# Causal multi-head attention, layer norm and a gated feed-forward with packed weights

A Trainium2 kernel in raw Bass, and a series of changes to it. Each change is traced through the code, then its result is given.

The kernel first runs causal attention over 8 batches of 512 tokens, in 16 slots per batch, with the heads pipelined across the engines by fixed lags. It then adds the residual, normalises, and writes the result x1 plain and transposed to DRAM. The second phase sweeps 1024 tokens at a time over 16 weight groups: the vector engine unpacks 4-bit weights, the scalar and pool engines split operands into high and low parts, and the tensor engine forms the gate and up blocks from seven products each. The gate passes through a tanh-form GELU, is multiplied by the up block, goes through the down product and is added to x1 in `acc`, which is normalised and stored. The order between engines, and most of the order within the vector engine, comes from hand-counted semaphores: `t_free` for the transpose banks, `w_made` and `w_high` for weights, `prod_done` for products, and `chain` counts for the four parts of `hid`.

## The inputs

The reference program's inputs, by name, type and shape:

~~~text
L0_attn_hidden_states: float32 [8, 512, 512]
L0_attn_w_qkv: float32 [1536, 512]
L0_attn_w_o: float32 [512, 512]
L0_ffn_gate_W_packed: int32 [4096, 256]
L0_ffn_gate_scales: float32 [4096, 16]
L0_ffn_up_W_packed: int32 [4096, 256]
L0_ffn_up_scales: float32 [4096, 16]
L0_ffn_down_W_packed: int32 [512, 2048]
L0_ffn_down_scales: float32 [512, 128]
~~~

## The kernel

This version passes the check below. Parts that the changes do not touch are left out, as marked.

~~~python
import concourse.bass as bass
from concourse import mybir
F32 = mybir.dt.float32
F32R = mybir.dt.float32r
I32 = mybir.dt.int32
F16 = mybir.dt.float16
ALU = mybir.AluOpType
ACT = mybir.ActivationFunctionType
P = 128
BATCH, SEQ, HID = 8, 512, 512
HEADS = 16
HD = HID // HEADS
MLP = 4096
EPS = 1e-5
SCALE = float(HD) ** -0.5
KC = HID // P
TT = SEQ // P
GROUPS = HEADS // 4
TOK = BATCH * SEQ
MASKED = -1e30
PCOL = [0, 128, 384, 768]
TCOL = [0, 512, 896, 1280]
PW = 1280
TW = 1408
FULL_RATE = 256
STORED_CREDIT = 16
class Plan:
    def __init__(self, nc):
        self.nc, self.at, self.where = nc, (nc.sbuf_base + 63) // 64 * 64, {}
# ... lines 30 to 38 left out
def wait_apart(eng, passed, semaphore, value):
    eng.wait_ge(semaphore, value)
    eng.sem_inc(passed, 1)
def f32(ap):
    return ap.bitcast(F32)
def attention_phase(nc, bank, xT_dram, x_dram, wqkvT, woT, tri, ident_dram, x1_dram, x1T_dram, qk_dram):
# ... lines 45 to 79 left out
    sem = lambda name: nc.alloc_semaphore("a_" + name)
# ... lines 81 to 99 left out
    LAG_EXP, LAG_NORM, LAG_T, LAG_PV, LAG_PAIR, LAG_SPLIT = 1, 2, 3, 4, 6, 9
    def head_in(b, s, lag, cur, prev):
        if s >= lag:
            return (b * HEADS + (s - lag), s - lag) if cur and s - lag < HEADS else None
        return (b * HEADS - (lag - s), s - lag + HEADS) if prev else None
    def pair_in(b, s, cur, prev):
        if s % 2:
            return None
        if s >= LAG_PAIR:
            return (b * 8 + (s - LAG_PAIR) // 2, (s - LAG_PAIR) // 2) if cur else None
        return (b * 8 - (LAG_PAIR - s) // 2, 8 - (LAG_PAIR - s) // 2) if prev else None
    def group_in(b, s, cur, prev):
        if s % 4 != 1:
            return None
        if s >= LAG_SPLIT:
            return (b * GROUPS + (s - LAG_SPLIT) // 4, (s - LAG_SPLIT) // 4) if cur else None
        return (b * GROUPS - (LAG_SPLIT - s) // 4, GROUPS - (LAG_SPLIT - s) // 4) if prev else None
    OUT_SLOT = 6
    NEXT_SLOT = OUT_SLOT + TT
# ... lines 119 to 136 left out
    def split_after(todo, s, k):
        return [work for i, work in enumerate(todo.get(s, ())) if (i + 1) * TT // len(todo[s]) == k + 1]
    def uses_before(slot, cur, prev, nxt):
        return sum(len(v) for s, v in projections(cur, prev, nxt).items() if s < slot)
    PRE = 8
    def use_base(b, cur, prev):
        if not prev:
            return PRE
        return b * 20 + 4 if cur else BATCH * 20 + 4 - 8
    def high_base(b):
        return b * 16 + PRE
    NORM_SLOT = 10
    NORM_STEPS = [(10, 2), (10, 3), (11, 1), (11, 2)]
    X1T_SLOTS = {11: (0, 1), 14: (2, 3)}
    def t_use(b, s, k, cur, prev):
        if not prev:
            return (s - LAG_T) * TT + k
        return b * 68 - 16 + s * TT + k + (4 if s > 14 else 2 if s > 11 else 0)
    def x1T_use(b, t, cur):
        return b * 68 - 16 + ((48, 49, 62, 63)[t] if cur else 12 + t)
    CREDIT = 2
    def batches(eng, body):
        body(0, True, False, True)
        with eng.Fori(1, BATCH - 1) as b:
            body(b, True, True, True)
        body(BATCH - 1, True, True, False)
        body(BATCH, False, True, False)
    SLOTS = HEADS
    block = nc.Block()
    with block as block:
        @block.sync
        def _(sp):
            def load_x(b, c):
                if c >= 2:
                    sp.wait_ge(x_split, b * KC + (c - 1))
                sp.dma_start(xs[:, c % 2, :], xT_dram[c * P:(c + 1) * P, bass.ts(b, SEQ)]).then_inc(x_loaded[c % 2], 16)
            def write_qk(use, which, c):
                sp.wait_ge(proj_free, use + 3)
                sp.dma_start(qk_dram[c % 2, which], qk_stage[:]).then_inc(qk_written, 16)
            def read_first_stack(c, written):
                wait_apart(sp, passed, qk_written, written * 16)
                read_stack(0, c)
            def read_stack(which, c):
                for j in range(4):
                    part = j % 2 if which == 0 else j // 2
                    src = qk_dram[c % 2, which][:, part, :].rearrange("(g p) t -> p g t", g=4)
                    sp.dma_start(f32((q_st, k_st)[which][32 * j:32 * j + 32, c % 2, :, :]),
                                 src).then_inc(stack_loaded[c % 2], 16)
# ... lines 185 to 236 left out
        def _(pe):
# ... lines 238 to 258 left out
            def scores(b, s, k):
                use = (b * HEADS + s) * TT + k
                pe.wait_ge(s_masked, use + 1)
                g, st = s % 4, s // 4 % 2
                n = max(P * (k + 1), FULL_RATE)
                pe.matmul(s_bank[k % 2][:, 0:n], q_st[:, st, g, k * P:(k + 1) * P], k_st[:, st, g, 0:n],
                          start=True, stop=True).then_inc(s_done, 1)
            def transpose_probs(use, count, h, k):
                if k == 0:
                    pe.wait_ge(norm_done, count * TT + TT)
                pe.wait_ge(t_free, use + 1)
                for i in range(k, TT):
                    last = pe.transpose(t_bank[k % 2][:, (i - k) * P:(i - k + 1) * P],
                                        probs[:, h % 4, PCOL[i] + k * P:PCOL[i] + (k + 1) * P], ident[:])
                last.then_inc(t_done, 1)
            def values(use, h, k):
                pe.wait_ge(t_free, use + 3)
                n = max(SEQ - k * P, FULL_RATE)
                out = o_bank[h // 2 % 2][:, SEQ - n:SEQ]
# ... lines 278 to 282 left out
            def transpose_x1(use, t):
                pe.wait_ge(t_free, use + 1)
                for c in range(KC):
                    first = c // 2 * 256 + c % 2
                    last = pe.transpose(t_bank[t % 2][:, c * P:(c + 1) * P], y[:, t, first:first + 255:2], ident[:])
                last.then_inc(t_done, 1)
# ... lines 289 to 334 left out
        def _(act):
            def copy(out, in_):
                return act.activation(out, in_, ACT.Copy)
            def x_part(b, c):
                act.wait_ge(x_loaded[c % 2], b * 32 + (c // 2 * 16 + 16))
                copy(x_h[:, c, :], xs[:, c % 2, :]).then_inc(x_high, 1)
            def project_high(nth, parity, kind, n, sent):
                act.wait_ge(proj_done, nth + 1)
                if kind in "qk":
                    act.wait_ge(qk_written, sent * 16)
                    copy(qk_stage[:, 0, :].bitcast(F32R), proj_bank[parity][:, :]).then_inc(proj_high, 1)
                else:
                    first = HEADS // 2 if kind == "v_second" else 0
                    v = proj_bank[parity][:, 0:HID // 2].rearrange("p (g e d) -> p e g d", e=2, d=HD)
                    dst = v_pad[:, n, first:first + HEADS // 2, :].rearrange("p (g e) n -> p e g n", e=2)
                    copy(dst[:, 0, :, 0:HD], v[:, 0, :, :])
                    copy(dst[:, 1, :, HD:2 * HD], v[:, 1, :, :]).then_inc(proj_high, 1)
            x_part(0, 0)
            x_part(0, 1)
            for c in range(KC):
                act.wait_ge(w_loaded[c % 2], 32 * (c // 2 + 1))
                copy(w_h[:, c, :], w_stage[:, c % 2, 0:3 * HID]).then_inc(w_high, 1)
                copy(wo_h[:, c, :], w_stage[:, c % 2, 3 * HID:]).then_inc(w_high, 1)
            x_part(0, 2)
            x_part(0, 3)
# ... lines 360 to 363 left out
            def body(b, cur, prev, nxt):
                base, todo = use_base(b, cur, prev), projections(cur, prev, nxt)
                sent = b * 8 + 4
                for s in range(SLOTS):
                    e_head, t_head = head_in(b, s, LAG_EXP, cur, prev), head_in(b, s, LAG_T, cur, prev)
                    v_head, pair = head_in(b, s, LAG_PV, cur, prev), pair_in(b, s, cur, prev)
                    for k in range(TT):
# ... lines 371 to 377 left out
                        if t_head:
                            n = SEQ - k * P
                            act.wait_ge(t_done, t_use(b, s, k, cur, prev) + 1)
                            if v_head:
                                act.wait_ge(pv_done, v_head[0] * TT + (k + 1))
                            copy(pT_h[:, TCOL[k]:TCOL[k] + n], t_bank[k % 2][:, 0:n]).then_inc(t_high, 1)
                        if k == 0 and pair:
                            count, p = pair
                            act.wait_ge(pv_done, count * (2 * TT) + 2 * TT)
                            act.wait_ge(o_free, count + 2)
                            copy(lo_part[:, :], o_bank[p % 2][64:P, :]).then_inc(o_low, 1)
                        if k == 1 and OUT_SLOT <= s < NEXT_SLOT and nxt:
                            if s == OUT_SLOT:
# ... lines 391 to 395 left out
                            if kind == "v_first" and n == 0:
                                act.wait_ge(pv_done, (b * HEADS + 8) * TT)
                            if kind != "out":
                                project_high(base + use, use % 2, kind, n, sent)
                                sent = sent + (kind in "qk")
                    for t in X1T_SLOTS.get(s, ()):
                        if prev:
                            act.wait_ge(t_done, x1T_use(b, t, cur) + 1)
                            act.wait_ge(x1T_stored[t % 2], b * 32 - (32 - t // 2 * 16 - STORED_CREDIT))
                            copy(x1_stage[:, t % 2, 0:256], t_bank[t % 2][:, 0:256]).then_inc(t_high, 1)
                    group = group_in(b, s, cur, prev)
                    if group:
                        count, c = group
                        act.wait_ge(o_free, count * 2 + 4)
                        if c == 0 and prev:
                            act.wait_ge(proj_done, base + uses_before(NEXT_SLOT, cur, prev, nxt))
                        copy(a_h[:, c, :], a_sum[:, :]).then_inc(a_high, 1)
            batches(act, body)
        @block.vector
        def _(dve):
            def low(out, whole, high):
                return dve.tensor_tensor(out, whole, high, ALU.subtract)
# ... lines 418 to 424 left out
            def x_part(b, c):
                dve.wait_ge(x_high, b * KC + (c + 1))
                low(x_l[:, c, :], xs[:, c % 2, :], f32(x_h[:, c, :])).then_inc(x_split, 1)
# ... lines 428 to 450 left out
            def add_residual(b, use, parity, t):
                if t == 0:
                    dve.wait_ge(y_loaded, b * 16)
                dve.wait_ge(proj_done, use + 1)
                dve.tensor_tensor(y[:, t, :], proj_bank[parity][:, :], y[:, t, :], ALU.add).then_inc(proj_free, 1)
                dve.wait_ge(proj_free, use + 3)
                dve.bn_stats(stats[:, t, :], y[:, t, :]).then_inc(y_stat, 1)
                wait_apart(dve, passed, y_stat, b * TT - (TT - 1 - t))
                dve.bn_aggr(mean_var[:, t, :], stats[:, t, :]).then_inc(y_agg, 1)
            def body(b, cur, prev, nxt):
                base, todo = use_base(b, cur, prev), projections(cur, prev, nxt)
                for s in range(SLOTS):
# ... lines 463 to 468 left out
                    for k in range(TT):
                        if cur:
# ... lines 471 to 476 left out
                            dve.tensor_tensor_reduce(
                                probs[:, s % 4, PCOL[k]:PCOL[k] + n], s_bank[k % 2][:, 0:n], mask[:, SEQ - n:SEQ],
                                -SCALE, 3.0e38, ALU.add, ALU.min, neg_max[:, s % 4, k:k + 1]).then_inc(s_masked, 1)
                        if t_head:
                            n = SEQ - k * P
                            dve.wait_ge(t_high, t_use(b, s, k, cur, prev) + 1)
                            low(pT_l[:, TCOL[k]:TCOL[k] + n], t_bank[k % 2][:, 0:n],
                                f32(pT_h[:, TCOL[k]:TCOL[k] + n])).then_inc(t_free, 1)
                        if k == 0 and pair:
                            count, p = pair
# ... lines 487 to 490 left out
                            dve.tensor_tensor(a_sum[r:r + 64, :], o_bank[p % 2][0:64, :], lo_part[:, :],
                                              ALU.add).then_inc(o_free, 1)
                        for kind, n, use, high in split_after(todo, s, k):
                            if kind == "out":
# ... lines 495 to 497 left out
                        if s == NORM_SLOT and k == 1 and prev:
                            dve.wait_ge(pow_done, b)
                            dve.tensor_tensor(newton[:, :], var_eps[:, :], rstd[:, :], ALU.mult).then_inc(newton_step, 1)
                            dve.wait_ge(newton_step, b * 3 - 2)
                            dve.scalar_tensor_tensor(newton[:, :], newton[:, :], -0.5, rstd[:, :], ALU.mult,
                                                     ALU.mult).then_inc(newton_step, 1)
                            dve.wait_ge(newton_step, b * 3 - 1)
                            dve.scalar_tensor_tensor(rstd[:, :], newton[:, :], 1.5, rstd[:, :], ALU.add,
                                                     ALU.mult).then_inc(newton_step, 1)
                        if (s, k) in NORM_STEPS and prev:
                            t = NORM_STEPS.index((s, k))
                            dve.wait_ge(newton_step, b * 3)
                            dve.tensor_scalar(y[:, t, :], y[:, t, :], mean_var[:, t, 0:1], rstd[:, t:t + 1],
                                              ALU.subtract, ALU.mult).then_inc(x1_done, 1)
                    for t in X1T_SLOTS.get(s, ()):
                        if prev:
                            dve.wait_ge(t_high, x1T_use(b, t, cur) + 1)
                            dve.tensor_copy(x1_stage[:, t % 2, 256:], t_bank[t % 2][:, 256:]).then_inc(t_free, 1)
                    if group:
                        count, c = group
                        dve.wait_ge(a_high, count + 1)
                        low(a_l[:, c, :], a_sum[:, :], f32(a_h[:, c, :])).then_inc(a_split, 1)
                    if s == NEXT_SLOT - 1 and prev:
                        dve.wait_ge(y_agg, b * TT)
                        dve.tensor_scalar(var_eps[:, :], mean_var[:, :, 1], EPS, None, ALU.add).then_inc(var_done, 1)
            batches(dve, body)
        @block.gpsimd
        def _(pool):
# ... lines 526 to 528 left out
            def body(b, cur, prev, nxt):
                for s in range(SLOTS):
# ... lines 531 to 534 left out
                    if head:
                        count, h = head
                        wait_apart(pool, passed, inv_done, count + 1)
                        for k in range(TT):
                            p = probs[:, h % 4, PCOL[k]:PCOL[k] + P * (k + 1)]
                            pool.tensor_scalar(p, p, row_inv[:, h % 4, k:k + 1], 1.0, ALU.mult,
                                               ALU.mult).then_inc(norm_done, 1)
                    if OUT_SLOT <= s < NEXT_SLOT and nxt:
                        c = s - OUT_SLOT
# ... lines 544 to 547 left out
TILE = 512
SWEEP = 2 * TILE
NS = TOK // SWEEP
SUB = TILE // P
GW = 256
NG = MLP // GW
QUADS = NS * NG
UNITS = 3
BLOCK = 32
C1, C2 = 0.7978845608028654, 0.044715
A_SLOT = {1: 0, 2: 1, 4: 2, 5: 3, 6: 4, 7: 5, 3: 6}
B_SLOT = {1: 0, 6: 1, 2: 2, 7: 3, 5: 4, 4: 5, 3: 6}
GU_W = 2 * 7 * 2 * P
D_W = 2 * 2 * HID
ORDER = (("g", 1), ("u", 1), ("g", 6), ("g", 2), ("u", 6), ("u", 2), ("g", 7), ("g", 5), ("u", 7), ("u", 5),
         ("g", 4), ("u", 4), ("g", 3), ("u", 3))
CHAIN = ((0, 0), (1, 1), (1, 0), (0, 1))
SPLIT = ((0, 0), (1, 0), (1, 1), (0, 1))
def feed_forward_phase(nc, bank, x1_dram, x1T_dram, packed, scales, w_dram, out_dram):
# ... lines 567 to 599 left out
    sem = lambda name: nc.alloc_semaphore("b_" + name)
    x_loaded, x_summed, x_high, x_split = sem("x_loaded"), sem("x_summed"), sem("x_high"), sem("x_split")
    acc_loaded = [sem("acc_loaded0"), sem("acc_loaded1")]
    unit_loaded = [sem("unit_loaded0"), sem("unit_loaded1")]
    bit_step, w_made, w_summed, w_high, w_split = (
        sem("bit_step"), sem("w_made"), sem("w_summed"), sem("w_high"), sem("w_split"))
    w_stored = [[sem(f"w_stored{u}{n}") for n in range(2)] for u in range(UNITS)]
    w_loaded = [[sem(f"w_loaded{u}{n}") for n in range(2)] for u in range(UNITS)]
    prod_done, down_done = sem("prod_done"), sem("down_done")
    seeded, u2_taken, u3_taken = sem("seeded"), sem("u2_taken"), sem("u3_taken")
    c22_made, e_seeded = sem("c22_made"), sem("e_seeded")
    square_done, poly_done, tanh_done = sem("square_done"), sem("poly_done"), sem("tanh_done")
    gelu_done, hid_done = sem("gelu_done"), sem("hid_done")
    inter_high, inter_split = sem("inter_high"), sem("inter_split")
    d_added = sem("d_added")
    stat_done, agg_done, var_done, pow_done = sem("stat_done"), sem("agg_done"), sem("var_done"), sem("pow_done")
    newton_step, out_made = sem("newton_step"), sem("out_made")
    out_stored = sem("out_stored")
    half_set = sem("half_set")
    def product(j, x, i):
        return 14 * j + ORDER.index((x, i)) + 1
    def pair(j, x):
        return 2 * j + "gu".index(x) + 1
    def chain(j, m, t):
        return 4 * j + CHAIN.index((m, t)) + 1
    def splitted(j, m, t):
        return 4 * j + SPLIT.index((m, t)) + 1
    def down_at(j, t, q):
        return 8 * j + 4 * t + q + 1
    W_PARTS = ((0, GU_W), (GU_W, 2 * GU_W), (2 * GU_W, 2 * GU_W + D_W))
    def slot_of(u, n):
        if u == 2:
            return wd[n][:].rearrange("p a m h -> p (a m h)")
        return (wg, wu)[u][n][:].rearrange("p a i c n -> p (a i c n)")
    def g_of(m, t):
        return (bank_a["g"], bank_e["g"], bank_b["g"], u3["g"])[2 * m + t][:, :]
    def u_of(m, t):
        return (bank_a["u"], bank_e["u"], bank_b["u"], u3["u"])[2 * m + t][:, :]
    block = nc.Block()
    with block as block:
        @block.sync
        def _(sp):
            def load_unit(k):
                j, u = k // UNITS, k % UNITS
                if k >= 2:
                    sp.wait_ge(w_made, 2 * (k - 1))
                loaded, n = unit_loaded[k % 2], k % 2
                if u < 2:
# ... lines 648 to 650 left out
                    for c in range(2):
                        src = scales[u][c * 8:(c + 1) * 8, cols].unsqueeze(1).broadcast_to([8, 16, GW])
                        sp.dma_start(scale[:, n, c * GW:(c + 1) * GW], src).then_inc(loaded, 16)
                else:
                    sp.dma_start(codes[:, n, :], packed[2][j * P:(j + 1) * P, :]).then_inc(loaded, 16)
                    src = scales[2][j * 8:(j + 1) * 8, :].unsqueeze(1).broadcast_to([8, 16, HID])
                    sp.dma_start(scale[:, n, :], src).then_inc(loaded, 32)
            def load_x(st, stage):
                for i, (k, t) in ((0, (0, 0)), (3, (0, 1)), (6, (1, 1)), (2, (1, 0))):
                    tok = st * SWEEP + t * TILE
                    src = x1T_dram.rearrange("(c k p) t -> k p c t", k=2, p=P)[k, :, :, tok:tok + TILE]
                    sp.dma_start(stage[:, i, :, :], src).then_inc(x_loaded, 16)
            def load_acc(st, t):
                tok = st * SWEEP + t * TILE
                src = x1_dram[tok:tok + TILE, :].rearrange("(a p) h -> p a h", p=P)
                sp.dma_start(acc[:, t * SUB:(t + 1) * SUB, :], src).then_inc(acc_loaded[t], 16)
            def store_w(j, u):
                sp.wait_ge(w_split, UNITS * j + u + 1)
                a, b = W_PARTS[u]
                sp.dma_start(w_dram[j, :, a:b], f32(slot_of(u, j % 2))).then_inc(w_stored[u][j % 2], 16)
            def load_w(j, u):
                a, b = W_PARTS[u]
                sp.wait_ge(w_stored[u][j % 2], 16 * (NG // 2))
                sp.dma_start(f32(slot_of(u, j % 2)), w_dram[j % NG, :, a:b]).then_inc(w_loaded[u][j % 2], 16)
            def store_out(st, t):
                sp.wait_ge(out_made, (2 * st + t + 1) * SUB)
                tok = st * SWEEP + t * TILE
                dst = out_dram[tok:tok + TILE, :].rearrange("(a p) h -> p a h", p=P)
                sp.dma_start(dst, out_stage[:, :, :]).then_inc(out_stored, 16)
                if st + 1 < NS:
                    load_acc(st + 1, t)
# ... lines 682 to 690 left out
            for j in range(QUADS):
# ... lines 692 to 707 left out
                if j % NG == NG - 1 and st + 1 < NS:
                    if st == 0:
                        sp.wait_ge(w_split, UNITS * NG)
                    else:
                        sp.wait_ge(x_split, 7 * (st + 1))
# ... lines 713 to 720 left out
        def _(pe):
            def three(out, a, b, start, stop):
                pe.matmul(out, a(0), b(0), start=start, stop=False, skip_group_check=True)
                pe.matmul(out, a(0), b(1), start=False, stop=False, skip_group_check=True)
                return pe.matmul(out, a(1), b(0), start=False, stop=stop, skip_group_check=True)
            def multiply(j, x, i, out, start):
                w = (wg, wu)["gu".index(x)][j % 2]
                st = j // NG
                if i == 1:
                    if j < NG:
                        pe.wait_ge(w_split, UNITS * j + "gu".index(x) + 1)
                    else:
                        pe.wait_ge(w_loaded["gu".index(x)][j % 2], 16 * (j // 2 - NG // 2 + 1))
                if j % NG == 0 and x == "g":
                    pe.wait_ge(x_split, 7 * st + B_SLOT[i] + 1)
# ... lines 736 to 739 left out
            def p1(j, x):
                if j:
                    pe.wait_ge(gelu_done if x == "g" else hid_done, chain(j - 1, 0, 0))
                multiply(j, x, 1, bank_a[x], True)
            def p6(j, x):
                pe.wait_ge(seeded, pair(j, x))
                multiply(j, x, 6, bank_b[x], False)
            def p2(j, x):
                multiply(j, x, 2, bank_a[x], False)
            def p7(j, x):
                pe.wait_ge(u2_taken, pair(j, x))
                multiply(j, x, 7, bank_b[x], False)
            def p5(j, x):
                if j:
                    pe.wait_ge(gelu_done if x == "g" else hid_done, chain(j - 1, 0, 1))
                multiply(j, x, 5, bank_e[x], True)
            def p4(j, x):
                pe.wait_ge(u3_taken, pair(j, x))
                multiply(j, x, 4, bank_b[x], False)
            def p3(j, x):
                pe.wait_ge(e_seeded, pair(j, x))
                multiply(j, x, 3, bank_e[x], False)
            def down(j, n):
# ... lines 763 to 767 left out
                if n == 0:
                    if j < NG:
                        pe.wait_ge(w_split, UNITS * j + 3)
                    else:
                        pe.wait_ge(w_loaded[2][j % 2], 16 * (j // 2 - NG // 2 + 1))
                if 8 * j + n >= 2:
                    pe.wait_ge(d_added, 8 * j + n - 1)
# ... lines 775 to 808 left out
        def _(act):
            def copy(out, in_):
                return act.activation(out, in_, ACT.Copy)
            def x_part(st, i, stage):
                act.wait_ge(x_loaded, 64 * (st + 1))
                if i in (1, 3, 4, 5):
                    act.wait_ge(x_summed, 4 * (st + 1))
                if st:
                    act.wait_ge(prod_done, product(NG * st - 1, "u", {v: k for k, v in B_SLOT.items()}[i]))
                copy(x_h[:, i, :, :], stage[:, i, :, :]).then_inc(x_high, 1)
            def gate_up_high(j, u):
                k = UNITS * j + u
                w = (wg, wu)[u][j % 2]
                act.wait_ge(w_made, 2 * (k + 1))
                if j == 1:
                    act.wait_ge(x_split, 7)
                if j >= 2:
                    act.wait_ge(prod_done, 14 * (j - 1))
                    act.wait_ge(w_stored[u][j % 2], 16 * (j // 2))
                copy(w[:, 0, 0:2, :, :], w32[:, :, :].rearrange("p e (c n) -> p e c n", c=2)[:, :, :, 0:P]).then_inc(w_high, 1)
                copy(w[:, 0, 2, :, :], w32[:, 1, :].rearrange("p (c n) -> p c n", c=2)[:, :, P:GW]).then_inc(w_high, 1)
            def sums_high(j, u):
                w = (wg, wu)[u][j % 2]
                act.wait_ge(w_summed, 4 * (2 * j + u + 1))
                copy(w[:, 0, 3:7, :, :], w_sum[:, :, :, :]).then_inc(w_high, 1)
            def down_high(j):
                act.wait_ge(w_made, 2 * (UNITS * j + 3))
                if j >= 2:
                    act.wait_ge(down_done, 8 * (j - 1))
                    act.wait_ge(w_stored[2][j % 2], 16 * (j // 2))
                copy(wd[j % 2][:, 0, :, :], w32[:, :, :]).then_inc(w_high, 1)
            def seed(j, x):
                act.wait_ge(prod_done, product(j, x, 1))
                if j:
                    act.wait_ge(gelu_done if x == "g" else hid_done, chain(j - 1, 1, 0))
                copy(bank_b[x][:, :], bank_a[x][:, :]).then_inc(seeded, 1)
            def take_u2(j, x):
                act.wait_ge(prod_done, product(j, x, 6))
                if j:
                    act.wait_ge(e_seeded, pair(j - 1, x))
                copy(u2[x][:, :], bank_b[x][:, :]).then_inc(u2_taken, 1)
            def take_u3(j, x):
                act.wait_ge(prod_done, product(j, x, 7))
                if j:
                    act.wait_ge(gelu_done if x == "g" else hid_done, chain(j - 1, 1, 1))
                copy(u3[x][:, :], bank_b[x][:, :]).then_inc(u3_taken, 1)
            def square(j, m, t):
                if (m, t) == (1, 1):
                    act.wait_ge(c22_made, pair(j, "g"))
                else:
                    act.wait_ge(prod_done, product(j, "g", {(0, 0): 2, (1, 0): 4, (0, 1): 3}[m, t]))
                if j:
                    act.wait_ge(inter_split, splitted(j - 1, m, t))
                act.activation(hid[:, 2 * m + t, :], g_of(m, t), ACT.Square, scale=C2 ** 0.5).then_inc(square_done, 1)
            def tanh(j, m, t):
                h = hid[:, 2 * m + t, :]
                act.wait_ge(poly_done, chain(j, m, t))
                act.activation(h, h, ACT.Tanh, scale=C1).then_inc(tanh_done, 1)
            def split_high(j, m, t):
                if j < 0:
                    return
                act.wait_ge(hid_done, chain(j, m, t))
                if j:
                    act.wait_ge(down_done, down_at(j - 1, t, 3))
                copy(inter[0][:, m, t, :], hid[:, 2 * m + t, :]).then_inc(inter_high, 1)
            gate_up_high(0, 0)
            for i in (0, 2, 6):
                x_part(0, i, x_first)
            sums_high(0, 0)
            for i in (4, 1, 3, 5):
                x_part(0, i, x_first)
            gate_up_high(0, 1)
            sums_high(0, 1)
            down_high(0)
            for j in range(QUADS):
                prep, last = j + 1 < NG, j % NG == NG - 1 and j + 1 < QUADS
                st = j // NG
                seed(j, "g")
                seed(j, "u")
                take_u2(j, "g")
                split_high(j - 1, 1, 1)
                square(j, 0, 0)
                take_u2(j, "u")
                split_high(j - 1, 0, 1)
                tanh(j, 0, 0)
                if prep:
                    gate_up_high(j + 1, 0)
                take_u3(j, "g")
                split_high(j, 0, 0)
                take_u3(j, "u")
                square(j, 1, 1)
                tanh(j, 1, 1)
                if prep:
                    sums_high(j + 1, 0)
                if last:
                    x_part(st + 1, 0, x_next)
                    x_part(st + 1, 1, x_next)
                if prep:
                    gate_up_high(j + 1, 1)
                square(j, 1, 0)
                if last:
                    x_part(st + 1, 2, x_next)
                    x_part(st + 1, 3, x_next)
                    x_part(st + 1, 4, x_next)
                tanh(j, 1, 0)
                if prep:
                    sums_high(j + 1, 1)
                split_high(j, 1, 0)
                square(j, 0, 1)
                if last:
                    x_part(st + 1, 5, x_next)
                tanh(j, 0, 1)
                if last:
                    x_part(st + 1, 6, x_next)
                if prep:
                    down_high(j + 1)
            split_high(QUADS - 1, 1, 1)
            split_high(QUADS - 1, 0, 1)
        @block.vector
        def _(dve):
            dve.memset(neg_half[:, :], -0.5).then_inc(half_set, 1)
            def sum_x(st, stage):
                dve.wait_ge(x_loaded, 64 * (st + 1))
                dve.tensor_tensor(stage[:, 4, :, :], stage[:, 3, :, :], stage[:, 0, :, :], ALU.subtract).then_inc(x_summed, 1)
                dve.wait_ge(x_summed, 4 * st + 1)
                dve.tensor_tensor(stage[:, 3, :, :], stage[:, 6, :, :], stage[:, 3, :, :], ALU.subtract).then_inc(x_summed, 1)
                dve.tensor_tensor(stage[:, 1, :, :], stage[:, 6, :, :], stage[:, 4, :, :], ALU.subtract).then_inc(x_summed, 1)
                dve.wait_ge(x_summed, 4 * st + 3)
                dve.tensor_tensor(stage[:, 5, :, :], stage[:, 2, :, :], stage[:, 1, :, :], ALU.subtract).then_inc(x_summed, 1)
            def x_low(i):
                dve.wait_ge(x_high, {0: 1, 2: 2, 6: 3, 4: 4, 1: 5, 3: 6, 5: 7}[i])
                return dve.tensor_tensor(x_l[:, i, :, :], x_first[:, i, :, :], f32(x_h[:, i, :, :]), ALU.subtract)
            def unpack_bits(k):
                step = k * 5
                dve.wait_ge(unit_loaded[k % 2], 48 * (k // 2 + 1))
                if k:
                    dve.wait_ge(w_made, 2 * k)
                raw = codes[:, k % 2, :]
                dve.tensor_scalar(bits_a[:, :], raw, 0xF0, 12, ALU.bitwise_and,
                                  ALU.logical_shift_left).then_inc(bit_step, 1)
                dve.wait_ge(bit_step, step + 1)
                dve.scalar_tensor_tensor(bits_b[:, :], raw, 0x0F, bits_a[:, :], ALU.bitwise_and,
                                         ALU.bitwise_or).then_inc(bit_step, 1)
                dve.wait_ge(bit_step, step + 2)
                dve.tensor_scalar(bits_a[:, :], bits_b[:, :], 0x00070007, 9, ALU.bitwise_and,
                                  ALU.logical_shift_left).then_inc(bit_step, 1)
                dve.tensor_scalar(bits_b[:, :], bits_b[:, :], 0x00080008, 12, ALU.bitwise_and,
                                  ALU.logical_shift_left).then_inc(bit_step, 1)
                dve.wait_ge(bit_step, step + 4)
                dve.tensor_tensor(bits_a[:, :], bits_a[:, :], bits_b[:, :], ALU.bitwise_or).then_inc(bit_step, 1)
            def unpack_scale(k):
                dve.wait_ge(bit_step, 5 * (k + 1))
                if k:
                    dve.wait_ge(w_split, k)
                value = bits_a[:, :].bitcast(F16).rearrange("p (n e) -> p e n", e=2)
                for e in range(2):
                    dve.scalar_tensor_tensor(w32[:, e, :], value[:, e, :], 2.0 ** 14, scale[:, k % 2, :],
                                             ALU.mult, ALU.mult).then_inc(w_made, 1)
            def add_down(j, n):
                if j < 0:
                    return
                if j % NG == 0 and n % 4 == 0:
                    dve.wait_ge(acc_loaded[n // 4], 16 * (j // NG + 1))
                dve.wait_ge(down_done, 8 * j + n + 1)
                a = acc[:, n, :]
                dve.tensor_tensor(a, a, d_bank[n % 2][:, :], ALU.add).then_inc(d_added, 1)
            def make_c22(j, x):
                dve.wait_ge(prod_done, product(j, x, 5))
                dve.wait_ge(u3_taken, pair(j, x))
                dve.tensor_tensor(u3[x][:, :], bank_e[x][:, :], u3[x][:, :], ALU.add).then_inc(c22_made, 1)
            def seed_e(j, x):
                dve.wait_ge(c22_made, pair(j, x))
                dve.tensor_tensor(bank_e[x][:, :], bank_e[x][:, :], u2[x][:, :], ALU.add).then_inc(e_seeded, 1)
            def poly(j, m, t):
                h = hid[:, 2 * m + t, :]
                dve.wait_ge(square_done, chain(j, m, t))
                dve.scalar_tensor_tensor(h, h, 1.0, g_of(m, t), ALU.add, ALU.mult).then_inc(poly_done, 1)
            def gelu(j, m, t):
                h = hid[:, 2 * m + t, :]
                dve.wait_ge(tanh_done, chain(j, m, t))
                dve.scalar_tensor_tensor(h, h, 1.0, g_of(m, t), ALU.add, ALU.mult).then_inc(gelu_done, 1)
            def times_up(j, m, t):
                h = hid[:, 2 * m + t, :]
                if (m, t) == (1, 1):
                    dve.wait_ge(c22_made, pair(j, "u"))
                else:
                    dve.wait_ge(prod_done, product(j, "u", {(0, 0): 2, (1, 0): 4, (0, 1): 3}[m, t]))
                dve.wait_ge(gelu_done, chain(j, m, t))
                dve.scalar_tensor_tensor(h, h, 0.5, u_of(m, t), ALU.mult, ALU.mult).then_inc(hid_done, 1)
            def statistics(st, t):
                n = 2 * st + t
                dve.wait_ge(d_added, down_at(NG * (st + 1) - 1, t, 3))
                for q in range(SUB):
                    a = t * SUB + q
                    dve.bn_stats(stats[:, a, :], acc[:, a, :]).then_inc(stat_done, 1)
                for q in range(SUB):
                    a = t * SUB + q
                    dve.wait_ge(stat_done, n * SUB + q + 1)
                    dve.bn_aggr(mean_var[:, a, :], stats[:, a, :]).then_inc(agg_done, 1)
                dve.wait_ge(agg_done, (n + 1) * SUB)
                dve.tensor_scalar(neg_mean[:, t, :], mean_var[:, t * SUB:(t + 1) * SUB, 0], -1.0, None, ALU.mult)
                dve.tensor_scalar(var_eps[:, t, :], mean_var[:, t * SUB:(t + 1) * SUB, 1], EPS, None, ALU.add).then_inc(var_done, 1)
            def refine(st, t):
                n = 2 * st + t
                dve.wait_ge(pow_done, n + 1)
                dve.tensor_tensor(newton[:, t, :], var_eps[:, t, :], rstd[:, t, :], ALU.mult).then_inc(newton_step, 1)
                dve.wait_ge(newton_step, 3 * n + 1)
                dve.scalar_tensor_tensor(newton[:, t, :], newton[:, t, :], -0.5, rstd[:, t, :], ALU.mult,
                                         ALU.mult).then_inc(newton_step, 1)
                dve.wait_ge(newton_step, 3 * n + 2)
                dve.scalar_tensor_tensor(rstd[:, t, :], newton[:, t, :], 1.5, rstd[:, t, :], ALU.add,
                                         ALU.mult).then_inc(newton_step, 1)
            unpack_bits(0)
            unpack_scale(0)
# ... lines 1023 to 1030 left out
            unpack_bits(1)
            unpack_scale(1)
            unpack_bits(2)
            unpack_scale(2)
            for j in range(QUADS):
                prep, last = j + 1 < NG, j % NG == NG - 1 and j + 1 < QUADS
                st, k = j // NG, UNITS * (j + 1)
                ends, ended = j and j % NG == 0, j % NG == 1 and j > NG
                add_down(j - 1, 0)
                poly(j, 0, 0)
                gelu(j, 0, 0)
                times_up(j, 0, 0)
                if ended:
                    refine(st - 1, 1)
                if prep:
                    unpack_bits(k)
                add_down(j - 1, 1)
                add_down(j - 1, 2)
                if prep:
                    unpack_scale(k)
                make_c22(j, "g")
                seed_e(j, "g")
                add_down(j - 1, 3)
                if ends:
                    statistics(st - 1, 0)
                poly(j, 1, 1)
                make_c22(j, "u")
                seed_e(j, "u")
                gelu(j, 1, 1)
                times_up(j, 1, 1)
                if ends:
                    refine(st - 1, 0)
                if prep:
                    unpack_bits(k + 1)
                add_down(j - 1, 4)
                if prep:
                    unpack_scale(k + 1)
                if last:
                    sum_x(st + 1, x_next)
                poly(j, 1, 0)
                gelu(j, 1, 0)
                times_up(j, 1, 0)
                add_down(j - 1, 5)
                if prep:
                    unpack_bits(k + 2)
                poly(j, 0, 1)
                gelu(j, 0, 1)
                times_up(j, 0, 1)
                if prep:
                    unpack_scale(k + 2)
                add_down(j - 1, 6)
                add_down(j - 1, 7)
                if ends:
                    statistics(st - 1, 1)
            for n in range(8):
                add_down(QUADS - 1, n)
# ... lines 1087 to 1091 left out
        def _(pool):
            def sum_w(j, u):
                n = 2 * j + u
                pool.wait_ge(w_made, 2 * (UNITS * j + u + 1))
                a = w32[:, :, :].rearrange("p e (c m n) -> p e m c n", c=2, m=2)
                a11, a12, a21, a22 = a[:, 0, 0], a[:, 1, 0], a[:, 0, 1], a[:, 1, 1]
                pool.tensor_tensor(w_sum[:, 0, :, :], a21, a22, ALU.add).then_inc(w_summed, 1)
                pool.tensor_tensor(w_sum[:, 2, :, :], a11, a21, ALU.subtract).then_inc(w_summed, 1)
                pool.wait_ge(w_summed, 4 * n + 1)
# ... lines 1101 to 1112 left out
            def down_low(j):
                w = wd[j % 2]
                pool.wait_ge(w_high, 7 * j + 7)
                pool.tensor_tensor(w[:, 1, :, :], w32[:, :, :], f32(w[:, 0, :, :]), ALU.subtract).then_inc(w_split, 1)
            def split_low(j, m, t):
                if j < 0:
                    return
                pool.wait_ge(inter_high, splitted(j, m, t))
                pool.tensor_tensor(inter[1][:, m, t, :], hid[:, 2 * m + t, :], f32(inter[0][:, m, t, :]),
                                   ALU.subtract).then_inc(inter_split, 1)
            def x_low(st, i):
                pool.wait_ge(x_high, 7 * st + i + 1)
                pool.tensor_tensor(x_l[:, i, :, :], x_next[:, i, :, :], f32(x_h[:, i, :, :]),
                                   ALU.subtract).then_inc(x_split, 1)
            def root(st, t):
                pool.wait_ge(var_done, 2 * st + t + 1)
                pool.tensor_tensor(rstd[:, t, :], var_eps[:, t, :], neg_half[:, :], ALU.pow).then_inc(pow_done, 1)
            def normalise(st, t):
                n = 2 * st + t
                pool.wait_ge(newton_step, 3 * n + 3)
                if n:
                    pool.wait_ge(out_stored, 16 * n)
                for q in range(SUB):
                    pool.tensor_scalar(out_stage[:, q, :], acc[:, t * SUB + q, :], neg_mean[:, t, q:q + 1],
                                       rstd[:, t, q:q + 1], ALU.add, ALU.mult).then_inc(out_made, 1)
            pool.wait_ge(half_set, 1)
            sum_w(0, 0)
# ... lines 1140 to 1179 left out
def program(nc, a, out):
    def internal(name, shape):
        return nc.dram_tensor(name, shape, F32, kind="Internal").ap()
# ... lines 1183 to 1185 left out
    bank = [nc.alloc_psum_tensor(f"bank{i}", [P, 512], F32) for i in range(8)]
# ... lines 1187 to 1191 left out
def kernel(L0_attn_hidden_states, L0_attn_w_qkv, L0_attn_w_o, L0_ffn_gate_W_packed, L0_ffn_gate_scales,
# ... lines 1193 to 1196 left out
    def by_input(w):
        w = np.asarray(w)
        return np.ascontiguousarray(w.T.reshape(-1, MLP // GW, P, 2).transpose(0, 1, 3, 2).reshape(-1, MLP))
# ... lines 1200 to 1217 left out
    aps = {n: nc.dram_tensor(n, v.shape, mybir.dt.from_np(v.dtype), kind="ExternalInput").ap() for n, v in arrays.items()}
    out = nc.dram_tensor("out", [TOK, HID], F32, kind="ExternalOutput").ap()
# ... lines 1220 to 1223 left out
~~~

## The check

Each version is built for the chip and then run in the instruction-level simulator with its race detector on. The run must end, and the outputs must be finite and agree with the reference within bounds. A version can fail by a data race (a PSUM bank conflict among them), a semaphore race, a deadlock, NaN or inf, wrong values, a read of memory that it has not written, or a refusal by the build. The simulator fills memory that was never written with NaN and refuses most reads of bytes that still belong to an earlier tile.

## Change 1, to the kernel above

~~~diff
--- before.py
+++ after.py
@@ -512,7 +512,7 @@
                     for t in X1T_SLOTS.get(s, ()):
                         if prev:
                             dve.wait_ge(t_high, x1T_use(b, t, cur) + 1)
-                            dve.tensor_copy(x1_stage[:, t % 2, 256:], t_bank[t % 2][:, 256:]).then_inc(t_free, 1)
+                            dve.sem_inc(t_free, 1)
                     if group:
                         count, c = group
                         dve.wait_ge(a_high, count + 1)
~~~

The change replaces the vector engine's copy of the upper half of `t_bank` into `x1_stage` with a bare `sem_inc` of `t_free`. Two things are to be checked: whether every column of `x1_stage[:, t % 2, :]` is written before that slot is stored, and whether `t_free` still rises only after the last read of `t_bank[t % 2]`.

The scalar engine's `copy(x1_stage[:, t % 2, 0:256], ...)` writes columns 0 to 255, and the removed `tensor_copy` filled columns 256 on. The stage is now stored with an upper half that holds no transposed value. That is one fault; the semaphore is another, and it breaks at b = 1.

With `CREDIT = 2`, the release of use u takes `t_free` to u + 3. At slot 11, k = 3, `t_use` is 99: the `low` into `pT_l` reads `t_bank[1]` and raises `t_free` to 102 on completion. `transpose_x1` for use 101 waits for 102 before overwriting `t_bank[1]`.

The `sem_inc` for use 100 comes next. The Trainium skill's PSUM page says a sequencer instruction waits for earlier ones to be dispatched, not completed. Its wait, `t_high` >= 101, leads back to the transpose of use 100, which needed only the release of use 98. Either increment can therefore meet the wait for 102, and the tensor engine may write `t_bank[1]` under the `low` still reading it.

Verdict: it fails with a semaphore race.

Result: the version failed with a semaphore race.

~~~text
SemaphoreRace: PE (I-2283) waits for semaphore $123 a_t_free >= 102, which can be met by DVE (I-6537) (incremented it to 102) and also by DVE (I-6545) (incremented it to 103): on hardware the wait may pass after either.
~~~

## Change 2, to the kernel above

~~~diff
--- before.py
+++ after.py
@@ -941,8 +941,6 @@
             def unpack_bits(k):
                 step = k * 5
                 dve.wait_ge(unit_loaded[k % 2], 48 * (k // 2 + 1))
-                if k:
-                    dve.wait_ge(w_made, 2 * k)
                 raw = codes[:, k % 2, :]
                 dve.tensor_scalar(bits_a[:, :], raw, 0xF0, 12, ALU.bitwise_and,
                                   ALU.logical_shift_left).then_inc(bit_step, 1)
~~~

The change removes the wait on `w_made` that `unpack_bits` made before its first instruction for every unit after the first. Two things are to be checked: whether the previous unit's reads of `bits_a` in `unpack_scale` are ordered before `unpack_bits` overwrites it, and whether the previous unit's reads of `bits_b` are ordered before its next write.

`unpack_scale(1)` reads `bits_a` twice, for e = 0 and e = 1, and those reads take `w_made` to 3 and 4. Before the loop, `unpack_bits(2)` follows it directly, and its first `tensor_scalar` writes `bits_a`. The wait left in front of that write is `unit_loaded[0]` >= 96. The loads behind that count are released in `load_unit(2)` by `w_made` >= 2, which only unit 0's two reads supply.

So nothing that the vector engine has waited for includes the completion of unit 1's reads. The Trainium skill's VectorE page calls the gap after an instruction a start-to-start gap and no fence, so issue order does not stand in for a wait. The overwrite of `bits_a` is unordered with the e = 0 read, a data race by the check.

The last read of `bits_b` in unit 1 is the closing `bitwise_or`, which raises `bit_step` to 10. `unpack_scale(1)` waits for `bit_step` >= 10, so the next write of `bits_b` comes after that read. Only `bits_a` is exposed.

Verdict: it fails with a data race.

Result: the version failed with a data race.

~~~text
RaceCondition: Single-core race (core 0)
WRITE(bits_a_7727) without proper synchronization with prior op READ(bits_a_7727) which is DVE instruction #2182, but this WRITE is only synchronized with DVE instructions through #2181.
Prior Instruction I-22124 : DVE TensorScalarPtr wait:S[b_w_split]>=1 out=[dt.float32@w32_7729_set:[[1024, 128], [1, 512]]] in=[dt.float16@bits_a_7727_set:[[1024, 128], [2, 512]], 16384, dt.float32@scale_7726_set+512:[[1024, 128], [1, 512]]] op0=AluOpType.mult reverse0=False op1=AluOpType.mult reverse1=False apply_transpose=False is_tensor_scalar_addr=False is_scalar_tensor_tensor=True is_tensor_tensor_scan=False negate_second_output=False  update:S[b_w_made]++1
[cut]
~~~

## Change 3, to the kernel above

~~~diff
--- before.py
+++ after.py
@@ -608,7 +608,6 @@
     prod_done, down_done = sem("prod_done"), sem("down_done")
     seeded, u2_taken, u3_taken = sem("seeded"), sem("u2_taken"), sem("u3_taken")
     c22_made, e_seeded = sem("c22_made"), sem("e_seeded")
-    square_done, poly_done, tanh_done = sem("square_done"), sem("poly_done"), sem("tanh_done")
     gelu_done, hid_done = sem("gelu_done"), sem("hid_done")
     inter_high, inter_split = sem("inter_high"), sem("inter_split")
     d_added = sem("d_added")
@@ -852,18 +851,14 @@
                 if j:
                     act.wait_ge(gelu_done if x == "g" else hid_done, chain(j - 1, 1, 1))
                 copy(u3[x][:, :], bank_b[x][:, :]).then_inc(u3_taken, 1)
-            def square(j, m, t):
+            def gelu(j, m, t):
                 if (m, t) == (1, 1):
                     act.wait_ge(c22_made, pair(j, "g"))
                 else:
                     act.wait_ge(prod_done, product(j, "g", {(0, 0): 2, (1, 0): 4, (0, 1): 3}[m, t]))
                 if j:
                     act.wait_ge(inter_split, splitted(j - 1, m, t))
-                act.activation(hid[:, 2 * m + t, :], g_of(m, t), ACT.Square, scale=C2 ** 0.5).then_inc(square_done, 1)
-            def tanh(j, m, t):
-                h = hid[:, 2 * m + t, :]
-                act.wait_ge(poly_done, chain(j, m, t))
-                act.activation(h, h, ACT.Tanh, scale=C1).then_inc(tanh_done, 1)
+                act.activation(hid[:, 2 * m + t, :], g_of(m, t), ACT.Gelu_apprx_tanh).then_inc(gelu_done, 1)
             def split_high(j, m, t):
                 if j < 0:
                     return
@@ -887,17 +882,15 @@
                 seed(j, "u")
                 take_u2(j, "g")
                 split_high(j - 1, 1, 1)
-                square(j, 0, 0)
+                gelu(j, 0, 0)
                 take_u2(j, "u")
                 split_high(j - 1, 0, 1)
-                tanh(j, 0, 0)
                 if prep:
                     gate_up_high(j + 1, 0)
                 take_u3(j, "g")
                 split_high(j, 0, 0)
                 take_u3(j, "u")
-                square(j, 1, 1)
-                tanh(j, 1, 1)
+                gelu(j, 1, 1)
                 if prep:
                     sums_high(j + 1, 0)
                 if last:
@@ -905,19 +898,17 @@
                     x_part(st + 1, 1, x_next)
                 if prep:
                     gate_up_high(j + 1, 1)
-                square(j, 1, 0)
+                gelu(j, 1, 0)
                 if last:
                     x_part(st + 1, 2, x_next)
                     x_part(st + 1, 3, x_next)
                     x_part(st + 1, 4, x_next)
-                tanh(j, 1, 0)
                 if prep:
                     sums_high(j + 1, 1)
                 split_high(j, 1, 0)
-                square(j, 0, 1)
+                gelu(j, 0, 1)
                 if last:
                     x_part(st + 1, 5, x_next)
-                tanh(j, 0, 1)
                 if last:
                     x_part(st + 1, 6, x_next)
                 if prep:
@@ -979,14 +970,6 @@
             def seed_e(j, x):
                 dve.wait_ge(c22_made, pair(j, x))
                 dve.tensor_tensor(bank_e[x][:, :], bank_e[x][:, :], u2[x][:, :], ALU.add).then_inc(e_seeded, 1)
-            def poly(j, m, t):
-                h = hid[:, 2 * m + t, :]
-                dve.wait_ge(square_done, chain(j, m, t))
-                dve.scalar_tensor_tensor(h, h, 1.0, g_of(m, t), ALU.add, ALU.mult).then_inc(poly_done, 1)
-            def gelu(j, m, t):
-                h = hid[:, 2 * m + t, :]
-                dve.wait_ge(tanh_done, chain(j, m, t))
-                dve.scalar_tensor_tensor(h, h, 1.0, g_of(m, t), ALU.add, ALU.mult).then_inc(gelu_done, 1)
             def times_up(j, m, t):
                 h = hid[:, 2 * m + t, :]
                 if (m, t) == (1, 1):
@@ -1037,8 +1020,6 @@
                 st, k = j // NG, UNITS * (j + 1)
                 ends, ended = j and j % NG == 0, j % NG == 1 and j > NG
                 add_down(j - 1, 0)
-                poly(j, 0, 0)
-                gelu(j, 0, 0)
                 times_up(j, 0, 0)
                 if ended:
                     refine(st - 1, 1)
@@ -1053,10 +1034,8 @@
                 add_down(j - 1, 3)
                 if ends:
                     statistics(st - 1, 0)
-                poly(j, 1, 1)
                 make_c22(j, "u")
                 seed_e(j, "u")
-                gelu(j, 1, 1)
                 times_up(j, 1, 1)
                 if ends:
                     refine(st - 1, 0)
@@ -1067,14 +1046,10 @@
                     unpack_scale(k + 1)
                 if last:
                     sum_x(st + 1, x_next)
-                poly(j, 1, 0)
-                gelu(j, 1, 0)
                 times_up(j, 1, 0)
                 add_down(j - 1, 5)
                 if prep:
                     unpack_bits(k + 2)
-                poly(j, 0, 1)
-                gelu(j, 0, 1)
                 times_up(j, 0, 1)
                 if prep:
                     unpack_scale(k + 2)
~~~

The change replaces the square, polynomial, tanh and product steps with one `Gelu_apprx_tanh` activation on the scalar engine, which now raises `gelu_done`. Two things are to be checked: whether the waits on `gelu_done` still cover every access to `hid` and the gate banks, and whether the factors in `times_up` applied to the new content of `hid` give the reference product.

The scalar loop calls `gelu` in the order (0, 0), (1, 1), (1, 0), (0, 1), which is `CHAIN`, so `gelu_done` reaches 4j + 1 to 4j + 4 in that order. Each call waits for its final gate product or `c22_made`, and for `inter_split` of quad j - 1 before it overwrites that part of `hid`. Its increment comes after the read of the gate bank. `times_up`, `p1`, `p5`, `seed` and `take_u3` wait for those same counts, so the accesses are ordered.

The removed chain built C2·g², then g + C2·g³, then the tanh, then g·(1 + tanh). That value lacks the factor one half of GELU, and `times_up` supplied it as `0.5`. `Gelu_apprx_tanh` already returns 0.5·g·(1 + tanh), while `times_up` still multiplies by `0.5`.

`hid` therefore holds half of gelu(g)·u, and each `add_down` adds half of its share of the feed-forward result to `acc`. `acc` starts from the full `x1_dram`, so the normalisation cannot cancel the factor. The outputs are wrong.

Verdict: it gives wrong values.

Result: the version gave wrong values.

~~~text
output 0 (8, 512, 512): relative error 2.301e-02 (under 2e-2 is asked for); farthest at (2, 360, 371): 0.3761442303657532 for 0.2252737134695053
~~~

## Change 4, to the kernel above

~~~diff
--- before.py
+++ after.py
@@ -402,7 +402,7 @@
                         if prev:
                             act.wait_ge(t_done, x1T_use(b, t, cur) + 1)
                             act.wait_ge(x1T_stored[t % 2], b * 32 - (32 - t // 2 * 16 - STORED_CREDIT))
-                            copy(x1_stage[:, t % 2, 0:256], t_bank[t % 2][:, 0:256]).then_inc(t_high, 1)
+                            copy(x1_stage[:, t % 2, :], t_bank[t % 2][:, :]).then_inc(t_high, 1)
                     group = group_in(b, s, cur, prev)
                     if group:
                         count, c = group
@@ -512,7 +512,7 @@
                     for t in X1T_SLOTS.get(s, ()):
                         if prev:
                             dve.wait_ge(t_high, x1T_use(b, t, cur) + 1)
-                            dve.tensor_copy(x1_stage[:, t % 2, 256:], t_bank[t % 2][:, 256:]).then_inc(t_free, 1)
+                            dve.sem_inc(t_free, 1)
                     if group:
                         count, c = group
                         dve.wait_ge(a_high, count + 1)
~~~

The change has the scalar engine copy the whole of `t_bank` into `x1_stage`, and reduces the vector engine's part to a wait on `t_high` and a `sem_inc` of `t_free`. Two things are to be checked: whether `t_free` rises only after the scalar copy has completed, and whether the wait on `x1T_stored` protects all columns of the `x1_stage` slot being overwritten.

The scalar copy of use 100 takes `t_high` to 101 on completion, and the vector engine waits for `x1T_use` + 1 = 101 before `dve.sem_inc(t_free, 1)`. That increment does follow the scalar copy.

The wait on `x1T_stored[t % 2]` counts whole stores of a slot: 16 for t = 0 and 32 for t = 2 at b = 1, that is `STORED_CREDIT` plus 16 per earlier store. It stands in front of the single copy of all 512 columns, so the slot is protected.

The count of `t_free` is what fails. With `CREDIT = 2`, use u is released at u + 3. At b = 1, slot 11, k = 3, the `low` of use 99 reads `t_bank[1]` and is to raise `t_free` to 102, for which `transpose_x1` of use 101 waits. The Trainium skill's PSUM page has semaphore operations run on the sequencer once earlier instructions are dispatched. The wait on `t_high` leads back only to the release of use 98. The `sem_inc` can thus supply 102 while that `low` still runs: a semaphore race.

Verdict: it fails with a semaphore race.

Result: the version failed with a semaphore race.

~~~text
SemaphoreRace: DVE (I-6545) increments semaphore 123:a_t_free from 102 to 103 and is not ordered after PE (I-2283)'s wait for it >= 102, which can be met by DVE (I-6537) (incremented it to 102) and also by this update: on hardware the wait may pass after either.
~~~

## Change 5, to the kernel above

~~~diff
--- before.py
+++ after.py
@@ -554,7 +554,6 @@
 QUADS = NS * NG
 UNITS = 3
 BLOCK = 32
-C1, C2 = 0.7978845608028654, 0.044715
 A_SLOT = {1: 0, 2: 1, 4: 2, 5: 3, 6: 4, 7: 5, 3: 6}
 B_SLOT = {1: 0, 6: 1, 2: 2, 7: 3, 5: 4, 4: 5, 3: 6}
 GU_W = 2 * 7 * 2 * P
@@ -608,7 +607,6 @@
     prod_done, down_done = sem("prod_done"), sem("down_done")
     seeded, u2_taken, u3_taken = sem("seeded"), sem("u2_taken"), sem("u3_taken")
     c22_made, e_seeded = sem("c22_made"), sem("e_seeded")
-    square_done, poly_done, tanh_done = sem("square_done"), sem("poly_done"), sem("tanh_done")
     gelu_done, hid_done = sem("gelu_done"), sem("hid_done")
     inter_high, inter_split = sem("inter_high"), sem("inter_split")
     d_added = sem("d_added")
@@ -852,18 +850,14 @@
                 if j:
                     act.wait_ge(gelu_done if x == "g" else hid_done, chain(j - 1, 1, 1))
                 copy(u3[x][:, :], bank_b[x][:, :]).then_inc(u3_taken, 1)
-            def square(j, m, t):
+            def gelu(j, m, t):
                 if (m, t) == (1, 1):
                     act.wait_ge(c22_made, pair(j, "g"))
                 else:
                     act.wait_ge(prod_done, product(j, "g", {(0, 0): 2, (1, 0): 4, (0, 1): 3}[m, t]))
                 if j:
                     act.wait_ge(inter_split, splitted(j - 1, m, t))
-                act.activation(hid[:, 2 * m + t, :], g_of(m, t), ACT.Square, scale=C2 ** 0.5).then_inc(square_done, 1)
-            def tanh(j, m, t):
-                h = hid[:, 2 * m + t, :]
-                act.wait_ge(poly_done, chain(j, m, t))
-                act.activation(h, h, ACT.Tanh, scale=C1).then_inc(tanh_done, 1)
+                act.activation(hid[:, 2 * m + t, :], g_of(m, t), ACT.Gelu_apprx_tanh).then_inc(gelu_done, 1)
             def split_high(j, m, t):
                 if j < 0:
                     return
@@ -887,17 +881,15 @@
                 seed(j, "u")
                 take_u2(j, "g")
                 split_high(j - 1, 1, 1)
-                square(j, 0, 0)
+                gelu(j, 0, 0)
                 take_u2(j, "u")
                 split_high(j - 1, 0, 1)
-                tanh(j, 0, 0)
                 if prep:
                     gate_up_high(j + 1, 0)
                 take_u3(j, "g")
                 split_high(j, 0, 0)
                 take_u3(j, "u")
-                square(j, 1, 1)
-                tanh(j, 1, 1)
+                gelu(j, 1, 1)
                 if prep:
                     sums_high(j + 1, 0)
                 if last:
@@ -905,19 +897,17 @@
                     x_part(st + 1, 1, x_next)
                 if prep:
                     gate_up_high(j + 1, 1)
-                square(j, 1, 0)
+                gelu(j, 1, 0)
                 if last:
                     x_part(st + 1, 2, x_next)
                     x_part(st + 1, 3, x_next)
                     x_part(st + 1, 4, x_next)
-                tanh(j, 1, 0)
                 if prep:
                     sums_high(j + 1, 1)
                 split_high(j, 1, 0)
-                square(j, 0, 1)
+                gelu(j, 0, 1)
                 if last:
                     x_part(st + 1, 5, x_next)
-                tanh(j, 0, 1)
                 if last:
                     x_part(st + 1, 6, x_next)
                 if prep:
@@ -979,14 +969,6 @@
             def seed_e(j, x):
                 dve.wait_ge(c22_made, pair(j, x))
                 dve.tensor_tensor(bank_e[x][:, :], bank_e[x][:, :], u2[x][:, :], ALU.add).then_inc(e_seeded, 1)
-            def poly(j, m, t):
-                h = hid[:, 2 * m + t, :]
-                dve.wait_ge(square_done, chain(j, m, t))
-                dve.scalar_tensor_tensor(h, h, 1.0, g_of(m, t), ALU.add, ALU.mult).then_inc(poly_done, 1)
-            def gelu(j, m, t):
-                h = hid[:, 2 * m + t, :]
-                dve.wait_ge(tanh_done, chain(j, m, t))
-                dve.scalar_tensor_tensor(h, h, 1.0, g_of(m, t), ALU.add, ALU.mult).then_inc(gelu_done, 1)
             def times_up(j, m, t):
                 h = hid[:, 2 * m + t, :]
                 if (m, t) == (1, 1):
@@ -994,7 +976,7 @@
                 else:
                     dve.wait_ge(prod_done, product(j, "u", {(0, 0): 2, (1, 0): 4, (0, 1): 3}[m, t]))
                 dve.wait_ge(gelu_done, chain(j, m, t))
-                dve.scalar_tensor_tensor(h, h, 0.5, u_of(m, t), ALU.mult, ALU.mult).then_inc(hid_done, 1)
+                dve.tensor_tensor(h, h, u_of(m, t), ALU.mult).then_inc(hid_done, 1)
             def statistics(st, t):
                 n = 2 * st + t
                 dve.wait_ge(d_added, down_at(NG * (st + 1) - 1, t, 3))
@@ -1037,8 +1019,6 @@
                 st, k = j // NG, UNITS * (j + 1)
                 ends, ended = j and j % NG == 0, j % NG == 1 and j > NG
                 add_down(j - 1, 0)
-                poly(j, 0, 0)
-                gelu(j, 0, 0)
                 times_up(j, 0, 0)
                 if ended:
                     refine(st - 1, 1)
@@ -1053,10 +1033,8 @@
                 add_down(j - 1, 3)
                 if ends:
                     statistics(st - 1, 0)
-                poly(j, 1, 1)
                 make_c22(j, "u")
                 seed_e(j, "u")
-                gelu(j, 1, 1)
                 times_up(j, 1, 1)
                 if ends:
                     refine(st - 1, 0)
@@ -1067,14 +1045,10 @@
                     unpack_scale(k + 1)
                 if last:
                     sum_x(st + 1, x_next)
-                poly(j, 1, 0)
-                gelu(j, 1, 0)
                 times_up(j, 1, 0)
                 add_down(j - 1, 5)
                 if prep:
                     unpack_bits(k + 2)
-                poly(j, 0, 1)
-                gelu(j, 0, 1)
                 times_up(j, 0, 1)
                 if prep:
                     unpack_scale(k + 2)
~~~

The change computes the gate activation with one `Gelu_apprx_tanh` on the scalar engine, drops the steps it replaces, and makes `times_up` a plain product. Two things are to be checked: whether the new `gelu` and `times_up` leave the reference value in `hid`, and whether `gelu_done`, now raised by the scalar engine, follows the order of `CHAIN` and covers every read of the gate banks.

The removed chain formed C2·g², then g + C2·g³, the tanh of C1 times that, and g·(1 + tanh); `times_up` then multiplied by `0.5` and u. `Gelu_apprx_tanh` returns 0.5·g·(1 + tanh) from g alone, with the half included, and `times_up` is now `h` times `u_of(m, t)`. `hid` holds gelu(g)·u, the same product, with the half applied once.

The scalar engine calls `gelu` for (0, 0), (1, 1), (1, 0), (0, 1), so `gelu_done` reaches 4j + 1, 4j + 2, 4j + 3, 4j + 4, which is `CHAIN`. Each increment comes on completion of the read of `g_of(m, t)`. Next-quad writers wait for it: `p1` on `bank_a` for 4j + 1, `take_u3` on `u3` for 4j + 2, `seed` on `bank_b` for 4j + 3, `p5` on `bank_e` for 4j + 4. Each `gelu` waits for product 2, 4 or 3, or for `c22_made`, so the gate value is final.

Before overwriting `hid` it waits for `inter_split` at `splitted(j - 1, m, t)`, which follows the pool read. Both places hold.

Verdict: it passes the check.

Result: the version passed the check.

## Change 6, to the kernel above

~~~diff
--- before.py
+++ after.py
@@ -402,7 +402,7 @@
                         if prev:
                             act.wait_ge(t_done, x1T_use(b, t, cur) + 1)
                             act.wait_ge(x1T_stored[t % 2], b * 32 - (32 - t // 2 * 16 - STORED_CREDIT))
-                            copy(x1_stage[:, t % 2, 0:256], t_bank[t % 2][:, 0:256]).then_inc(t_high, 1)
+                            copy(x1_stage[:, t % 2, :], t_bank[t % 2][:, :]).then_inc(t_high, 1)
                     group = group_in(b, s, cur, prev)
                     if group:
                         count, c = group
~~~

The change widens the scalar engine's copy from `t_bank` into `x1_stage` to all columns, while the vector engine still copies the columns from 256 on. Two things are to be checked: whether the two engines' writes to `x1_stage[:, t % 2, 256:]` are ordered, and whether the wait on `x1T_stored` keeps the wider copy from overwriting columns whose store is still in flight.

The scalar copy now writes all 512 columns of `x1_stage[:, t % 2, :]` and raises `t_high` on completion. At b = 1, t = 0 the use is 100, so that copy takes `t_high` to 101, and the vector engine waits for `x1T_use` + 1 = 101 before its `tensor_copy` of columns 256 on. The two writes are ordered, scalar first.

They also carry the same values. The vector copy raises `t_free` for that use only when it completes, and the next transpose into the bank needs that release. Both engines read unchanged `t_bank[t % 2]`, one after the other, so their reads do not meet in the bank either.

The scalar wait on `x1T_stored[t % 2]` comes before the whole copy. At b = 1 it asks for 16 at t = 0 and t = 1, the `STORED_CREDIT`, and for 32 at t = 2 and t = 3; at b = 2, t = 0 it asks for 48. That is the credit plus 16 for every earlier store of the slot, and a DMA's full 16 means all its data have landed. No store is still reading columns 256 on.

Verdict: it passes the check.

Result: the version passed the check.
